# A change to a kernel

A Trainium2 kernel in raw Bass. Each change is traced through the code before it is run; then its result is given, and at the end why.

## The inputs

From the reference program:

~~~python
kernel_name = 'mk_macaron_d1_jaxref_r8_bceeae'
_drawn_inputs = setup_inputs
def setup_inputs(seed: int=0):
    np.random.seed(seed)
    _w = jnp.asarray
    def _L0_attn_setup():
        import jax, jax.numpy as jnp
        import numpy as np
        B, S, E, H = (2, 256, 128, 16)
        D = E // H
        key = jax.random.key(seed)
        ks = jax.random.split(key, 5)
        return {'hidden_states': jax.random.normal(ks[0], (B, S, E), dtype=jnp.float32), 'c_attn_w': jax.random.normal(ks[1], (E, 3 * E), dtype=jnp.float32) * 0.02, 'c_attn_b': jax.random.normal(ks[2], (3 * E,), dtype=jnp.float32) * 0.02, 'c_proj_w': jax.random.normal(ks[3], (E, E), dtype=jnp.float32) * 0.02, 'c_proj_b': jax.random.normal(ks[4], (E,), dtype=jnp.float32) * 0.02}
    _L0_attn_in = _L0_attn_setup()
    def _L0_ffn_setup():
        import jax, jax.numpy as jnp
        import numpy as np
        H, I, E_ROUTED, TOP_K = (128, 352, 7, 2)
        B, S = (4, 256)
        def _expert(h, g, u, d):
            return jnp.einsum('...i,hi->...h', jax.nn.silu(h @ g.T) * (h @ u.T), d)
        key = jax.random.key(seed)
        ks = jax.random.split(key, 10)
        sc = 0.02
        return {'x': jax.random.normal(ks[0], (B, S, H), dtype=jnp.float32), 'sg': jax.random.normal(ks[1], (I, H), dtype=jnp.float32) * sc, 'su': jax.random.normal(ks[2], (I, H), dtype=jnp.float32) * sc, 'sd': jax.random.normal(ks[3], (H, I), dtype=jnp.float32) * sc, 'rg': jax.random.normal(ks[4], (E_ROUTED, I, H), dtype=jnp.float32) * sc, 'ru': jax.random.normal(ks[5], (E_ROUTED, I, H), dtype=jnp.float32) * sc, 'rd': jax.random.normal(ks[6], (E_ROUTED, H, I), dtype=jnp.float32) * sc, 'wr': jax.random.normal(ks[7], (E_ROUTED, H), dtype=jnp.float32) * sc, 'rb': jnp.zeros((E_ROUTED,), dtype=jnp.float32)}
    _L0_ffn_in = _L0_ffn_setup()
    _d = {'L0_attn_hidden_states': _L0_attn_in['hidden_states'], 'L0_attn_c_attn_w': _L0_attn_in['c_attn_w'], 'L0_attn_c_attn_b': _L0_attn_in['c_attn_b'], 'L0_attn_c_proj_w': _L0_attn_in['c_proj_w'], 'L0_attn_c_proj_b': _L0_attn_in['c_proj_b'], 'L0_ffn_sg': _L0_ffn_in['sg'], 'L0_ffn_su': _L0_ffn_in['su'], 'L0_ffn_sd': _L0_ffn_in['sd'], 'L0_ffn_rg': _L0_ffn_in['rg'], 'L0_ffn_ru': _L0_ffn_in['ru'], 'L0_ffn_rd': _L0_ffn_in['rd'], 'L0_ffn_wr': _L0_ffn_in['wr'], 'L0_ffn_rb': _L0_ffn_in['rb']}
    _x0 = _d['L0_attn_hidden_states']
    _d['L0_attn_hidden_states'] = jax.random.normal(jax.random.fold_in(jax.random.key(seed), 1), (2, 1024, 128), dtype=_x0.dtype)
    del _x0
    return _d
def setup_inputs(seed=0):
    import zlib
    import numpy as np
    out = dict(_drawn_inputs(seed))
    spreads = {'L0_ffn_rb': (0.0, 0.8)}
    factors = {'L0_attn_c_attn_w': 8.0,
     'L0_attn_c_attn_b': 8.0,
     'L0_attn_c_proj_w': 8.0,
     'L0_attn_c_proj_b': 2.77,
     'L0_ffn_sg': 5.527,
     'L0_ffn_su': 5.253,
     'L0_ffn_sd': 5.278,
     'L0_ffn_rg': 8.0,
     'L0_ffn_ru': 8.0,
     'L0_ffn_rd': 8.0,
     'L0_ffn_wr': 8.0}
    for name, (base, spread) in spreads.items():
        noise = np.random.default_rng([zlib.crc32(name.encode()), seed]).standard_normal(out[name].shape)
        drawn = base * np.exp(spread * noise) if base else spread * noise
        out[name] = jnp.asarray(drawn.astype(out[name].dtype))
    for name, factor in factors.items():
        out[name] = (out[name] * factor).astype(out[name].dtype)
    return out
~~~

## The kernel

This version passes the check below. Parts that the changes do not touch are left out, as marked.

~~~python
from contextlib import ExitStack
import numpy as np
import concourse.bass as bass
from concourse import mybir
F32 = mybir.dt.float32
F32R = mybir.dt.float32r
BF16 = mybir.dt.bfloat16
ALU = mybir.AluOpType
ACT = mybir.ActivationFunctionType
AX = mybir.AxisListType
P = 128
BATCH, SEQ, EMB = 2, 1024, 128
HEADS, HDIM = 16, 8
TOKENS = BATCH * SEQ
TT = TOKENS // P
CHUNK = 512
NCH = TOKENS // CHUNK
TPC = CHUNK // P
HID, ROUTED = 352, 7
EXPERTS = ROUTED + 1
LN_EPS = 1e-5
SCALE = 1.0 / float(np.sqrt(HDIM))
MASKED = -1e30
GROUPS = BATCH * HEADS // 4
GPB = GROUPS // BATCH
KT = SEQ // P
NGATE = 8
def at(start, n):
    return slice(start, start + n) if isinstance(start, int) else bass.ds(start, n)
HT = [(0, P), (P, P), (2 * P, HID - 2 * P)]
GH, GL, UH, UL, DN = 0, HID, 2 * HID, 3 * HID, 4 * HID
WCOLS = 4 * HID + 3 * EMB
ACOLS = 3 * P
NJ = (2 * TOKENS + ROUTED * (P - 1)) // P
SPAN = 2 * TT
SPARES = TOKENS + NJ * P
HALF = TT // 2
PARTS = [(0, HALF), (HALF, TT)]
WHOLE = -(-(SEQ * 2 - ROUTED * (P - 1)) // P)
LISTS = [(0, WHOLE), (WHOLE, NJ - WHOLE)]
FIRST = (2 * SEQ + ROUTED * (P - 1)) // P
SEGS = 2 * ROUTED
REGION = TOKENS + P
EXTRA = NJ - 2 * TOKENS // P
SORTED = ROUTED * REGION + (EXTRA + 1) * P
FILLS = 2
BATCHES = [(0, 2), (2, 4), (6, 4), (10, 2), (12, 2)] + [(j, 4) for j in range(14, NJ, 4)]
assert sum(n for _, n in BATCHES) == NJ and {WHOLE, FIRST} <= {j for j, _ in BATCHES}
BATCH_OF = [b for b, (_, n) in enumerate(BATCHES) for _ in range(n)]
BEFORE = (TT, 11)
JOBS = [[("s", t) for t in range(b)] + [("r", j) for j in range(NJ)] + [("s", t) for t in range(b, TT)]
        for b in BEFORE]
NQ = NJ + TT
def shared_done(f, c):
    return max(q + 1 for q, (kind, t) in enumerate(JOBS[f]) if kind == "s" and t // TPC == c)
def n_bank(k, c):
    return (N_BANKS, MID_N_BANK, LATE_N_BANK)[k][c]
ONE_AT = (13, 9)
ONE_AT_AGAIN = (46, NQ)
ONE_UP = (NQ, NQ)
def at_bank(f, q):
    return AT_BANKS[q % 2 if ONE_AT[f] <= q < ONE_AT_AGAIN[f] else 0]
def up_bank(f, q):
    return q % 2 if q < ONE_UP[f] else 0
def batch_at(f, step):
    for b, (j, _) in enumerate(BATCHES):
        if step == BEFORE[f] + j - min(2 if f else max(b, 1), 1 if j == WHOLE else 2):
            return b
    return None
# ... lines 70 to 77 stand in the diff
ID, CODE = EMB, EMB + 1
def ring_count(f, ring, j):
    return 16 * (f * len(range(j % ring, NJ, ring)) + j // ring + 1)
HEAD_ROWS = P // 4
def maxima():
    whole = [[(i, 0, TPC)] for i in range(TPC, KT)]
    diagonal = [[(3, 0, 4)], [(7, 4, 4)], [(2, 0, 3)], [(6, 4, 3)], [(1, 0, 2), (5, 4, 2)], [(0, 0, 1), (4, 4, 1)]]
    kinds = whole + diagonal
    return [(kinds[k], j) for k in MAX_ORDER for j in range(4)]
MAX_ORDER = (1, 2, 0, 3, 6, 7, 8, 4, 5, 9)
MAXES = maxima()
NMAX = len(MAXES)
PER_HEAD = 2
def masked(n):
    i, k0, nb = MAXES[n][0][0]
    return k0 + nb == i + 1
PRODUCTS = [(0, 0), (1, 0), (3, 0), (2, 0)] + [(0, 1), (1, 1), (2, 1), (3, 1), (4, 1), (5, 1), (7, 1), (6, 1)]
NPV = len(PRODUCTS)
HALF_DONE = [TPC, NPV]
def query_range(kt, half):
    return max(kt * P, half * CHUNK), (half + 1) * CHUNK
def width(kt, half):
    q0, q1 = query_range(kt, half)
    return q1 - q0
STRIPS = [[0], [1, 2], [3], [4], [5], [6], [7], [8], [9, 10], [11]]
STRIP_OF = [w for w, products in enumerate(STRIPS) for _ in products]
UNITS = [(w, j) for w in range(len(STRIPS)) for j in range(4)]
NU = len(UNITS)
DIAGONAL = [PRODUCTS.index((kt, kt // TPC)) for kt in range(KT)]
MASK_ORDER = sorted(range(KT), key=lambda kt: DIAGONAL[kt])
def strip_width(w):
    return sum(width(*PRODUCTS[n]) for n in STRIPS[w])
def units_for(n):
    return 4 * (STRIP_OF[n] + 1)
PROBS = 4 * CHUNK
WIDE = [w for w in range(len(STRIPS)) if strip_width(w) == CHUNK]
NARROW = [w for w in range(len(STRIPS)) if strip_width(w) < CHUNK]
def freed_by(w):
    at, among, ring = (WIDE.index(w), WIDE, PROBS // CHUNK) if w in WIDE else (NARROW.index(w), NARROW, len(NARROW))
    before = among[(at - ring) % len(among)]
    return STRIPS[before][-1] + 1 - (NPV if at < ring else 0)
NARROW_WIDTH = CHUNK // 2
FREED_BY = [freed_by(w) for w in range(len(STRIPS))]
AHEAD = 12
LEAD = 22
MT_LATER = 3
OUT_AT = (10, 24)
def ring_of_body(nxt, nxt2):
    a = [("max", 1, n) for n in range(LEAD, NMAX)] if nxt else []
    b = [("max", 2, n) for n in range(LEAD)] if nxt2 else []
    ring = a[:OUT_AT[0]] + [("out", -1, 1)] + a[OUT_AT[0]:] + b[:MT_LATER]
    if nxt:
        ring += [("mrow", 1, 0), ("mrow", 1, 1)]
    ring += b[MT_LATER:]
    ring.insert(min(len(ring), OUT_AT[1]), ("out", 0, 0))
    return ring
RING_PROLOGUE = [("max", 0, n) for n in range(NMAX)] + [("max", 1, 0), ("mrow", 0, 0), ("mrow", 0, 1)] + \
                [("max", 1, n) for n in range(1, LEAD)]
LOOPED = GROUPS - 2
LOOP3 = LOOPED // 3
LOOP, LAST_BUT_ONE, LAST = 0, 1, 2
RINGS = [ring_of_body(True, True), ring_of_body(True, False), ring_of_body(False, False)]
ORDERS = ['KKRUURKaKKURRUURaKKKURRURUaaKKRURURKKRURUaKKUURRKKURURKKUURRRURaRUUURRRRURRUaRURRUUaURRUaUURRaRURURUKaKURRUKKRRUUKKaURRU', 'KKRUURKaKKURRUURaKKKURRURUaaKKRURURKKRURUaKKUURRKKURURKKUURRuauuuRRRuuauEuuauEuauuauuEuauuuEuauu', 'RuuauuEuauuEuEaauuuuEauuuuuuuEauuuRuuauuuauaaaaEW']
RINGN = len(RINGS[LOOP])
RING0 = [len(RING_PROLOGUE), len(RING_PROLOGUE), len(RING_PROLOGUE) + len(RINGS[LAST_BUT_ONE]) - RINGN]
RING_END = RING0[LAST] + RINGN * (GROUPS - 1) + len(RINGS[LAST])
def count(p, u, each, more):
    return p * (3 * each) + (u * each + more)
def loads(p, u, d):
    return p + ((u + d) // 3 + 1)
G_BANK, U_BANK, Y_BANK, Z_BANK, R_BANK = (0, 2), (1, 3), 4, 6, 7
AT_BANKS = (5, 7)
N_BANKS = (5, 4, 6, 6)
RING, SLOTS, O_BANK, END_BANK = (2, 5, 7, 3), (0, 1, 4), 6, 5
MID_N_BANK, Q_BANK, V_BANK = (7, 6, 0, 1), (7, 6, 6, 4), (6, 4, 0, 1)
WEIGHTS = [(w, slice(0, 1)) for w in ("g", "u")] + \
          [(w, slice(x0, x1)) for w in ("g", "u") for x0, x1 in ((1, 4), (4, EXPERTS))]
SHARED_WEIGHTS = 2
ROUTED_WEIGHTS = list(range(SHARED_WEIGHTS, len(WEIGHTS)))
RING_LAST = RING0[LAST] + RINGN * (GROUPS - 1)
# ... lines 158 to 171 left out
def place_memory(K, ctx):
# ... lines 173 to 176 left out
    K.z_dram = [K.nc.dram_tensor(f"z_rows{f}", (SORTED, ROW), F32, kind="Internal").ap() for f in range(2)]
    K.y_dram = [K.nc.dram_tensor(f"y_rows{f}", (SPARES + 2 * TOKENS, EMB), F32, kind="Internal").ap() for f in range(2)]
    K.q_dram = K.nc.dram_tensor("q_stack", (GROUPS * 4, 32, SEQ), F32, kind="Internal").ap()
    K.k_dram = K.nc.dram_tensor("k_stack", (GROUPS * 4, 32, SEQ), F32, kind="Internal").ap()
    K.out_tiles = K.result.rearrange("b (t p) e -> p (b t) e", p=P)
    K.x = sb("x", [P, TT, EMB])
    with ExitStack() as s:
        K.wall = sb("wall", [P, EXPERTS * WCOLS], F32R, scope=s)
    K.wall_f = sb("wall_f", [P, EXPERTS * WCOLS])
    K.small = {}
    for w in ("q", "v", "p"):
        for part in ("h", "l"):
            K.small[w + part] = sb(f"w{w}_{part}", [P, EMB], F32R)
    K.rw = sb("rw", [P, 2 * NGATE], F32R)
    K.ident = sb("ident", [P, P])
    K.ident_b = sb("ident_b", [P, P], BF16)
    K.mask_b = sb("mask_b", [P, P], BF16)
    K.b_q = sb("b_q", [P, 1])
    K.b_k = sb("b_k", [P, 1])
    K.b_qk = sb("b_qk", [P, 1])
    K.b_v = sb("b_v", [P, EMB])
    K.b_p = sb("b_p", [P, EMB])
    K.rb_row = sb("rb_row", [P, NGATE])
    K.rank = sb("rank", [P, NGATE])
    K.rank_i = sb("rank_i", [P, NGATE], mybir.dt.int32)
    K.lane_i = sb("lane_i", [P, 1], mybir.dt.int32)
    K.lane = sb("lane", [P, 1])
    K.stats = sb("stats", [P, NCH, TPC, 6])
    K.mv = sb("mv", [P, NCH, TPC, 2])
    K.var_e = sb("var_e", [P, NCH, TPC])
    K.half_neg = sb("half_neg", [P, TPC])
    K.rstd = sb("rstd", [P, NCH, TPC])
    K.mr_neg = sb("mr_neg", [P, NCH, TPC])
    K.z0 = sb("z0", [P, TPC, EMB])
    K.before_b = sb("before_b", [P, P], BF16)
    K.ones_b = sb("ones_b", [P, P], BF16)
    K.tile0 = sb("tile0", [P, NJ])
    K.ids = sb("ids", [P, TT])
    K.again = sb("again", [P, NGATE, TT])
    K.zero = sb("zero", [P, ROW])
    K.w = sb("w", [P, 2, TT])
    K.region = sb("region", [P, NGATE])
    K.spare = sb("spare", [P, NJ])
    K.rows_at = sb("rows_at", [P, NJ], mybir.dt.int32)
    K.d_run = sb("d_run", [P, NGATE * TT])
    K.d_cnt = sb("d_cnt", [P, N_CNT, NGATE])
    K.d_used = sb("d_used", [P, 1 + NGATE])
    K.pad_at = sb("pad_at", [P, ROUTED], mybir.dt.int32)
    K.to_row = sb("to_row", [P, NJ], mybir.dt.int32)
    K.slots = sb("slots", [P, SPAN], mybir.dt.int32)
    K.e_row = sb("e_row", [P, NJ])
    K.id_row = sb("id_row", [P, NJ])
    K.w_at = sb("w_at", [P, NJ], mybir.dt.int32)
# ... lines 230 to 291 left out
        K.zrow[1] = sb("zrow_late", [P, TT, ROW], scope=s)
    zrows = [[rows[:, c * TPC:(c + 1) * TPC, 0:EMB] for c in range(NCH)] for rows in K.zrow]
    K.z = [zrows[0], [K.z0[:, :, :], z1[:, :, :]] * 2, zrows[1]]
# ... lines 295 to 297 left out
    K.yc = [(yc0, yc1)[c // 2][:, c % 2] for c in range(NCH)]
# ... lines 299 to 305 left out
    K.q_f, K.q_h, K.q_l = ([early_q[:, c % 2, :] if c < 2 else late_q[:, c % 2, :] for c in range(NCH)]
                           for early_q, late_q in ((q_f0, q_f1), (q_h0, q_h1), (q_l0, q_l1)))
    with ExitStack() as s:
        K.o_all = sb("o_all", [P, GROUPS + 1, KT, 32], scope=s)
        K.probs = sb("probs", [P, 4 * PROBS], scope=s)
        K.vg = sb("vg", [P, KT, 4, 32], scope=s)
        K.queries = [None, None, sb("queries2", [P, SEQ], F32R, scope=s)]
        K.ot = sb("ot", [P, 2, CHUNK], scope=s)
        K.queries[0] = sb("queries0", [P, SEQ], F32R, scope=s)
        K.v_all = sb("v_all", [P, GROUPS, KT, 32], scope=s)
        K.queries[1] = sb("queries1", [P, SEQ], F32R, scope=s)
        K.rsum = sb("rsum", [P, 16, 1], scope=s)
        K.mxp = sb("mxp", [P, 4, KT, PER_HEAD], scope=s)
        K.nmax = sb("nmax", [P, 4, KT], scope=s)
        K.mm_hl = sb("mm_hl", [P, 2, 4, KT], F32R, scope=s)
        K.m_rows = sb("m_rows", [64, P], F32R, scope=s)
    K.psum = ctx.enter_context(K.nc.psum_tensor("psum", [P, 8, CHUNK], F32))
    K.ld = {n: sem(f"ld_{n}") for n in ("shared", "g", "u", "d", "small", "bias", "const", "out")}
    K.ld_x = [sem(f"ld_x{c}") for c in range(3)]
    K.passed = sem("passed")
    K.consts = sem("consts")
    K.w_hi, K.w_lo, K.w_lo_shared = sem("w_hi"), sem("w_lo"), sem("w_lo_shared")
    K.sw_hi, K.sw_lo = sem("sw_hi"), sem("sw_lo")
    K.padded, K.blank, K.padded0 = sem("padded"), sem("blank"), sem("act_padded")
    K.wiped, K.ranked = sem("wiped"), sem("ranked")
    K.NS = [{n: sem(f"n{k}_{n}") for n in
                  ("mv", "rstd", "mr", "z", "tr", "hi", "lo")} for k in range(3)]
    K.RS = {n: sem(f"r_{n}") for n in ROUTE_STEPS}
    K.FF = [{n: sem(f"f{k}_{n}") for n in
                 ("up", "silu", "act", "tr", "at", "down", "yev", "ids", "zt", "zhi", "zlo", "mix", "weighted")} for k in range(2)]
    K.z_sc = [sem(f"z_sc{h}") for h in range(2)]
    K.spares, K.given = sem("spares"), sem("given")
    K.numbered, K.rows_known = sem("numbered"), sem("rows_known")
    K.blank_rows = [sem(f"blank_rows{f}") for f in range(2)]
    K.z_ld = [sem(f"z_ld{b}") for b in range(len(BATCHES))]
    K.y_st = [sem(f"y_st{v}") for v in range(RING_Y)]
    K.y_ld = [sem(f"y_ld{c}") for c in range(NCH)]
    K.consts2 = sem("consts2")
    K.rested, K.rests = sem("rested"), 0
    K.A = {n: sem(f"a_{n}") for n in
            ("qk", "q", "qf", "qh", "ql", "v", "vev", "vb",
             "ring", "taken", "mm", "sp", "ex", "mk", "pv", "oev", "vg", "ready", "nm", "rs", "og", "otr", "oh", "ol", "op", "bp", "xup")}
    K.q_st = [sem(f"q_st{c}") for c in range(NCH)]
    K.q_first = sem("q_first")
    K.k_st = [sem(f"k_st{c}") for c in range(NCH)]
    K.ld_k = [sem(f"ld_k{u}") for u in range(3)]
    K.ld_r = [sem(f"ld_r{u}") for u in range(3)]
# ... lines 353 to 356 left out
def bank(K, n):
    return K.psum[:, n, :]
# ... lines 359 to 366 left out
def norm_sums_dve(K, k, c):
    e, v = K.nc.vector, norm_place(k, c)
    if k == 1:
        e.wait_ge(K.FF[0]["mix"], 2 * (c + 1))
# ... lines 371 to 477 left out
    e.tensor_tensor(r_log, r_log, logits[:, :, NGATE:], ALU.add).then_inc(s["step"], 1)
# ... lines 479 to 490 left out
        e.tensor_reduce(r_m, r_log, AX.X, ALU.max).then_inc(s["step"], 1)
# ... lines 492 to 674 left out
        zh, zl = K.zs_h[:, b % 2, cols], K.zs_l[:, b % 2, cols]
    if q >= ONE_UP[f]:
        e.wait_ge(s["act"], q)
    elif q >= 2:
        e.wait_ge(s["act"], q - 1)
    if f == 1 and q == 0:
        e.wait_ge(K.RS["slot"], routed(f, 0, "slot", 1))
    if f == 1 and q == 1:
        e.wait_ge(K.A["taken"], RING_END)
    for hi, lo, b in ((GH, GL, G_BANK[up_bank(f, q)]), (UH, UL, U_BANK[up_bank(f, q)])):
        dst = bank(K, b)[:, 0:HID]
        e.matmul(dst, zh, weight(K.wall, base, hi, HID), start=True, stop=False)
        e.matmul(dst, zh, weight(K.wall, base, lo, HID), start=False, stop=False)
        ins = e.matmul(dst, zl, weight(K.wall, base, hi, HID), start=False, stop=True)
    ins.then_inc(s["up"], 1)
def act_tr_pe(K, f, q):
    e, s = K.nc.tensor, K.FF[f]
    if q == 0:
        e.wait_ge(K.padded0, f + 1)
    if q == 0 and f == 0:
        e.wait_ge(K.sw_lo, 3)
    if q >= 2:
        e.wait_ge(s["at"], q - 1 if ONE_AT[f] < q < ONE_AT_AGAIN[f] else q)
    elif q:
        e.wait_ge(s["at"], q)
    if q == ONE_AT[f]:
        e.wait_ge(K.RS["slot"], routed(f, 1, "slot", 1))
    for _ in range(TR_AWAKE.get((f, q), 0)):
        busy_pe(K, bank(K, at_bank(f, q)))
    e.wait_ge(s["act"], q + 1)
    for k in range(3):
        ins = e.transpose(bank(K, at_bank(f, q))[:, k * P:(k + 1) * P], K.act[:, q % 2, k * P:(k + 1) * P], K.ident[:, :])
    ins.then_inc(s["tr"], 1)
LAST_ROUTED = BEFORE[1] + NJ - 1
def down_pe(K, f, q, base):
    e, s = K.nc.tensor, K.FF[f]
    if f == 0 and q == 0:
        e.wait_ge(K.ld["shared"], 16 * 3)
    elif f == 0 and q == BEFORE[f]:
        e.wait_ge(K.ld["d"], 16)
    e.wait_ge(s["at"], q + 1)
    e.wait_ge(s["yev"], q)
    for k in range(3):
        ins = e.matmul(bank(K, Y_BANK)[:, 0:EMB], K.at[:, q % 2, k * P:(k + 1) * P], weight(K.wall_f, base, DN + k * EMB, EMB),
                       start=(k == 0), stop=(k == 2), skip_group_check=True)
    ins.then_inc(s["down"], 1)
def rows_loaded(f, b):
    return 16 * (f + 1) * BATCHES[b][1]
def rows_tr_pe(K, f, b):
    e, s = K.nc.tensor, K.FF[f]
    if f == 0 and b == 0:
        e.wait_ge(K.w_lo, len(ROUTED_WEIGHTS))
    if b:
        e.wait_ge(s["zlo"], b)
    j0, n = BATCHES[b]
    if batch_late(f, b):
        for _ in range(ROWS_AWAKE[f]):
            busy_pe(K, bank(K, Z_BANK))
    e.wait_ge(K.z_ld[b], rows_loaded(f, b))
    for j in range(j0, j0 + n):
        ins = e.transpose(bank(K, Z_BANK)[:, (j - j0) * P:(j - j0 + 1) * P], rows_of(K, slice(j, j + 1))[:, 0, 0:EMB], K.ident[:, :])
    ins.then_inc(s["zt"], 1)
def load_place(K, f, j):
    if j in (0, WHOLE):
        K.nc.tensor.wait_ge(K.RS["at"], routed(f, 0 if j == 0 else 1, "at", 8))
    _, got = K.nc.values_load_multi_w_load_instructions(
        K.w_at[0:1, j:j + 1], engines=(mybir.EngineType.PE,), min_val=0, max_val=(ROUTED - 1) * WCOLS,
        skip_runtime_bounds_check_because="the number of a routed expert times a constant")
    return got[0]
def ffn_pe(K, f):
    e, bases = K.nc.tensor, {}
    for step in range(NQ + 2):
        if f == 0 and step == 0:
            e.wait_ge(K.w_lo_shared, SHARED_WEIGHTS)
        for what, c in (FRONT_PE if f == 0 else TAIL_PE).get(step, ()):
            late_pe(K, f, what, c)
        b = batch_at(f, step)
        if b is not None and not batch_late(f, b):
            rows_tr_pe(K, f, b)
        if step < NQ:
# ... lines 755 to 761 stand in the diff
            late_pe(K, f, what, c)
        if 0 <= step - 1 < NQ:
            act_tr_pe(K, f, step - 1)
        if step >= 2 and (f, step - 2) != (1, LAST_ROUTED):
            down_pe(K, f, step - 2, bases.get(step - 2, 0))
        if (f, step - 1) == (1, LAST_ROUTED):
            down_pe(K, f, step - 1, bases[step - 1])
        if batch_late(f, b):
            rows_tr_pe(K, f, b)
def silu_of(K, f, q):
    return K.v_all[:, 0:2, :, :].rearrange("p g t m -> p (g t m)")[:, 0:HID] if (f, q) == (1, 0) else K.silu[:, q % 2, :]
def silu_act(K, f, q):
    e, s = K.nc.scalar, K.FF[f]
    e.wait_ge(s["up"], q + 1)
    e.activation(silu_of(K, f, q), bank(K, G_BANK[up_bank(f, q)])[:, 0:HID], ACT.Silu).then_inc(s["silu"], 1)
def at_act(K, f, q):
    e, s = K.nc.scalar, K.FF[f]
    e.wait_ge(s["tr"], q + 1)
    if q >= 2:
        e.wait_ge(s["down"], q - 1)
    e.copy(K.at[:, q % 2, :], bank(K, at_bank(f, q))[:, 0:ACOLS]).then_inc(s["at"], 1)
def rows_hi_act(K, f, b):
    e, s = K.nc.scalar, K.FF[f]
    j0, n = BATCHES[b]
    e.wait_ge(s["zt"], b + 1)
    if b >= 2:
        e.wait_ge(s["up"], BEFORE[f] + BATCHES[b - 1][0])
    e.copy(K.zs_h[:, b % 2, 0:n * P], bank(K, Z_BANK)[:, 0:n * P]).then_inc(s["zhi"], 1)
def ffn_act(K, f):
    for step in range(NQ + 1):
        for what, c in TAIL_ACT.get(step, ()) if f == 1 else ():
            late_act(K, f, what, c)
        b = batch_at(f, step)
        if b is not None and not batch_late(f, b):
            rows_hi_act(K, f, b)
        if step < NQ and (f == 0 or step > 0):
            silu_act(K, f, step)
        for what, c in BETWEEN_ACT[f].get(step, ()):
            late_act(K, f, what, c)
        if step >= 1:
            at_act(K, f, step - 1)
        if batch_late(f, b):
            rows_hi_act(K, f, b)
        for what, c in BEHIND_ACT[f].get(step, ()):
            late_act(K, f, what, c)
def act_dve(K, f, q):
    e, s = K.nc.vector, K.FF[f]
    e.wait_ge(s["silu"], q + 1)
    if q >= 2:
        e.wait_ge(s["tr"], q - 1)
    act, silu, up = K.act[:, q % 2, 0:HID], silu_of(K, f, q), bank(K, U_BANK[up_bank(f, q)])[:, 0:HID]
    e.tensor_tensor(act, silu, up, ALU.mult).then_inc(s["act"], 1)
def rows_ids_dve(K, f, b):
    e, s = K.nc.vector, K.FF[f]
    j0, n = BATCHES[b]
    e.wait_ge(K.z_ld[b], rows_loaded(f, b))
    js = slice(j0, j0 + n)
    if j0 in (0, WHOLE):
        e.wait_ge(K.RS["at"], routed(f, 0 if b == 0 else 1, "at", 8))
    e.tensor_tensor(K.id_row[:, js], rows_of(K, js)[:, :, CODE], K.e_row[:, js], ALU.not_equal).then_inc(s["ids"], 1)
    e.wait_ge(s["ids"], 3 * b + 1)
    e.scalar_tensor_tensor(K.id_row[:, js], K.id_row[:, js], float(TOKENS), rows_of(K, js)[:, :, ID], ALU.mult, ALU.add)\
     .then_inc(s["ids"], 1)
    e.wait_ge(s["ids"], 3 * b + 2)
    e.tensor_tensor(K.to_row[:, js], K.id_row[:, js], K.spare[:, js], ALU.max).then_inc(s["ids"], 1)
def rows_lo_dve(K, f, b):
    e, s = K.nc.vector, K.FF[f]
    n = BATCHES[b][1] * P
    e.wait_ge(s["zhi"], b + 1)
    e.tensor_tensor(K.zs_l[:, b % 2, 0:n], bank(K, Z_BANK)[:, 0:n], K.zs_h[:, b % 2, 0:n].bitcast(F32), ALU.subtract)\
     .then_inc(s["zlo"], 1)
def yev_dve(K, f, q):
    e, s = K.nc.vector, K.FF[f]
    kind, n = JOBS[f][q]
    e.wait_ge(s["down"], q + 1)
    if kind == "r":
        if n >= RING_Y:
            e.wait_ge(K.y_st[n % RING_Y], ring_count(f, RING_Y, n - RING_Y))
        e.tensor_copy(K.ys[:, n % RING_Y, :], bank(K, Y_BANK)[:, 0:EMB]).then_inc(s["yev"], 1)
    else:
        e.scalar_tensor_tensor(K.x[:, n, :], bank(K, Y_BANK)[:, 0:EMB], 0.5, K.x[:, n, :], ALU.mult, ALU.add).then_inc(s["yev"], 1)
def mix_dve(K, f, c):
# ... lines 844 to 852 left out
    ins.then_inc(s["mix"], 1)
def mix_rest_dve(K, f, c):
    e, s = K.nc.vector, K.FF[f]
    x = K.x[:, c * TPC:(c + 1) * TPC, :]
    e.wait_ge(s["mix"], 2 * c + 1)
    e.wait_ge(s["weighted"], c + 1)
    e.tensor_tensor(x, x, K.yc[c][:, 1, :, :], ALU.add).then_inc(s["mix"], 1)
# ... lines 860 to 867 left out
def last_mix_dve(K, c, r):
# ... lines 869 to 872 left out
    if c == 2 and r == 1:
        e.wait_ge(s["mix"], 2 * c + 1)
# ... lines 875 to 877 left out
    ins.then_inc(s["mix"], 1)
# ... lines 879 to 886 left out
def last_sum_dve(K, c, r):
    e, x = K.nc.vector, K.x[:, c * TPC:(c + 1) * TPC, :]
    e.wait_ge(K.FF[1]["mix"], 2 * c + 1)
    e.wait_ge(K.FF[1]["weighted"], c)
    e.tensor_tensor(x, x, K.yc[c][:, r, :, :], ALU.add).then_inc(K.FF[1]["mix"], 1)
# ... lines 892 to 900 left out
def add_both_pool(K, c):
    e, x = K.nc.gpsimd, K.x[:, c * TPC:(c + 1) * TPC, :]
    e.wait_ge(K.FF[0]["yev"], shared_done(0, c))
    for r in range(2):
        e.wait_ge(K.ranked, 2 * (c - 2) + r + 1)
        if r == 1:
            e.wait_ge(K.FF[0]["mix"], 2 * c + 1)
        e.tensor_tensor(x, x, K.yc[c][:, r, :, :], ALU.add).then_inc(K.FF[0]["mix"], 1)
# ... lines 909 to 913 left out
def ffn_dve(K, f):
    for step in range(NQ + 2):
# ... lines 916 to 932 left out
        for what, c in BEHIND_DVE[f].get(step, ()):
# ... lines 934 to 988 left out
def rows_load_sp(K, f):
    e, known = K.nc.sync, []
    for b, (j0, n) in enumerate(BATCHES):
# ... lines 992 to 1011 left out
        for j, row in zip(range(j0, j0 + n), rows):
# ... lines 1013 to 1031 left out
def store_out(K, c):
    K.nc.sync.wait_ge(K.FF[1]["mix"], 2 * (c + 1))
# ... lines 1034 to 1067 left out
def start_act(K):
    e = K.nc.scalar
    e.dma_start(K.nat_attn[:, :], K.attn_w).then_inc(K.ld["small"], 16)
    e.dma_start(K.nat_proj[:, :], K.proj_w).then_inc(K.ld["small"], 16)
    e.wait_ge(K.padded, 2)
    e.dma_start(K.nat_route[:, 0:ROUTED], K.route_w).then_inc(K.ld["small"], 16)
# ... lines 1074 to 1133 left out
def wipe_pool(K, u, part):
    e, n = K.nc.gpsimd, SEQ // 2
    if (u, part) == (0, 0):
        e.wait_ge(K.w_lo, len(ROUTED_WEIGHTS))
# ... lines 1138 to 1141 left out
def query_weights_pe(K):
    e = K.nc.tensor
    e.wait_ge(K.ld["small"], 16 * N_SMALL)
# ... lines 1145 to 1150 left out
def router_weights_act(K):
    e = K.nc.scalar
    e.wait_ge(K.ld["small"], 16 * N_SMALL)
    e.wait_ge(K.padded, 1)
    e.copy(K.rw[:, 0:NGATE], K.nat_route[:, :]).then_inc(K.sw_hi, 1)
def small_weights_act(K):
    e = K.nc.scalar
    for w, src in small_sources(K):
        e.copy(K.small[w + "h"][:, :], src).then_inc(K.sw_hi, 1)
def query_weights_act(K):
    e = K.nc.scalar
    e.wait_ge(K.A["qk"], 1)
    e.copy(K.small["qh"][:, :], bank(K, AT_BANKS[0])[:, 0:EMB]).then_inc(K.sw_hi, 1)
# ... lines 1164 to 1170 left out
def weights_hi_act(K, m):
    e, w = K.nc.scalar, WEIGHTS[m][0]
    src, hi, _ = weights_of(K, m)
    if m < SHARED_WEIGHTS:
        e.wait_ge(K.ld["shared"], 16 * 3)
    else:
        e.wait_ge(K.ld[w], 16)
    e.copy(hi, src).then_inc(K.w_hi, 1)
# ... lines 1179 to 1182 left out
def weights_lo_pool(K, m):
    e, (src, hi, lo) = K.nc.gpsimd, weights_of(K, m)
    e.wait_ge(K.w_hi, m + 1)
    e.tensor_tensor(lo, src, hi.bitcast(F32), ALU.subtract).then_inc(K.w_lo_shared, 1)
# ... lines 1187 to 1191 left out
def query_weights_dve(K):
    e = K.nc.vector
    e.wait_ge(K.sw_hi, 4)
    e.tensor_tensor(K.small["ql"][:, :], bank(K, AT_BANKS[0])[:, 0:EMB], K.small["qh"][:, :].bitcast(F32), ALU.subtract)\
     .then_inc(K.sw_lo, 1)
    e.tensor_tensor(K.b_qk[:, :], bank(K, AT_BANKS[0])[:, EMB:EMB + 1], K.b_k[:, :], ALU.add).then_inc(K.sw_lo, 1)
def weights_small_dve(K):
    for w, src in small_sources(K):
        K.nc.vector.tensor_tensor(K.small[w + "l"][:, :], src, K.small[w + "h"][:, :].bitcast(F32), ALU.subtract)\
# ... lines 1201 to 1205 left out
def v_pe(K, c):
# ... lines 1207 to 1213 left out
    for t in range(TPC):
        tc = slice(c * CHUNK + t * P, c * CHUNK + (t + 1) * P)
        ins = three(K, e, bank(K, V_BANK[c])[:, t * P:(t + 1) * P], (K.zt_h[1][:, tc], K.zt_l[1][:, tc]),
                    (K.small["vh"][:, :], K.small["vl"][:, :]))
    ins.then_inc(K.A["v"], 1)
def q_pe(K, c):
# ... lines 1220 to 1223 left out
    three(K, e, bank(K, Q_BANK[c]), (K.small["qh"][:, :], K.small["ql"][:, :]), (K.zt_h[1][:, cols], K.zt_l[1][:, cols]))\
# ... lines 1225 to 1388 left out
def awake_pe(K, p, u, n):
    K.nc.tensor.wait_ge(K.A["ex"], count(p, u, NU, min(n - 2, NU)))
    busy_pe(K, slot(K, u, 0, n))
# ... lines 1392 to 1394 left out
def busy_pe(K, dst):
    for _ in range(2):
        full_pe(K, dst)
SECOND_PE = {0: (("v", 0), ("v", 1)), 26: (("n_tr", 2),), 30: (("n_tr", 3),), 31: (("q", 2),), 32: (("v", 2),),
             34: (("q", 3),), 36: (("v", 3),)}
SECOND_DVE = {18: (("n_stats", 2),), 21: (("n_mr", 2), ("n_stats", 3)), 23: (("n_mr", 3),), 28: (("n_lo", 2),), 32: (("n_lo", 3),)}
# ... lines 1401 to 1602 left out
def attn_sp(K):
# ... lines 1604 to 1618 left out
    queries_sp(K, 1, (4, HEADS))
    e.wait_ge(K.FF[0]["mix"], 4)
    keys_load(K, 0, 0, 1)
    e.wait_ge(K.q_st[1], 16 * 3)
    queries_load(K, 0, 0, 1)
    rows_load(K, 0, 0, 0, [RING_PROLOGUE.index(("mrow", 0, n)) for n in range(2)])
    for c in range(NCH // 2, NCH):
        queries_sp(K, c)
    for c in range(NCH // 2, NCH):
        e.wait_ge(K.k_st[c], 16 * 3)
        e.wait_ge(K.q_st[c], 16 * 3)
    for p in range(LOOP3):
        for u in range(3):
            sp_body(K, p, u, LOOP)
    sp_body(K, LOOP3, 0, LAST_BUT_ONE)
def proj_tr_pe(K, c):
    e, u = K.nc.tensor, c % 2
    if c < 2:
        e.wait_ge(K.A["taken"], RING_LAST + c + 1 - len(RING))
    else:
        e.wait_ge(K.A["ol"], c - 1)
    e.wait_ge(K.A["og"], c + 1)
    for t in range(TPC):
        ins = e.transpose(bank(K, PT_BANK[c])[:, t * P:(t + 1) * P], K.ao_f[:, u, t * P:(t + 1) * P], K.ident[:, :])
    ins.then_inc(K.A["otr"], 1)
def proj_mm(K, c):
    e, u = K.nc.tensor, c % 2
    e.wait_ge(K.A["ol"], c + 1)
    for t in range(TPC):
        tc = slice(t * P, (t + 1) * P)
        ins = three(K, e, bank(K, PM_BANK[c])[:, tc], (K.ao_h[:, u, tc], K.ao_l[:, u, tc]), (K.small["ph"][:, :], K.small["pl"][:, :]))
    ins.then_inc(K.A["op"], 1)
def gather_act(K, c):
    e, b, u = K.nc.scalar, c // 2, c % 2
    if c == 0:
        e.wait_ge(K.A["taken"], RING0[LAST_BUT_ONE] + RINGN * (GROUPS - 2))
    if c == 2:
        e.wait_ge(K.A["taken"], RING_END)
    elif c == 3:
        e.wait_ge(K.A["taken"], RING_END + 1)
    if c >= 2:
        e.wait_ge(K.A["otr"], c - 1)
    src = K.o_all[:, 1 + b * GPB:1 + (b + 1) * GPB, TPC * (c % 2):TPC * (c % 2) + TPC, :]
    e.copy(K.ao_f[:, u, :].rearrange("p (t g m) -> p g t m", g=GPB, m=32), src).then_inc(K.A["og"], 1)
def proj_act(K, c):
    e, u = K.nc.scalar, c % 2
    e.wait_ge(K.A["otr"], c + 1)
    if c >= 2:
        e.wait_ge(K.A["op"], c - 1)
    e.copy(K.ao_h[:, u, :], bank(K, PT_BANK[c])).then_inc(K.A["oh"], 1)
def proj_lo_dve(K, c):
    e, u = K.nc.vector, c % 2
    e.wait_ge(K.A["oh"], c + 1)
    e.tensor_tensor(K.ao_l[:, u, :], bank(K, PT_BANK[c]), K.ao_h[:, u, :].bitcast(F32), ALU.subtract).then_inc(K.A["ol"], 1)
def proj_x_dve(K, c):
    e = K.nc.vector
    e.wait_ge(K.A["op"], c + 1)
    xc = K.x[:, c * TPC:(c + 1) * TPC, :]
    e.tensor_tensor(xc, xc, bank(K, PM_BANK[c]).rearrange("p (t e) -> p t e", e=EMB), ALU.add).then_inc(K.A["xup"], 1)
def proj_bias_pool(K, c):
    xc = K.x[:, c * TPC:(c + 1) * TPC, :]
    K.nc.gpsimd.tensor_tensor(xc, xc, K.b_p[:, :].unsqueeze(1).to_broadcast([P, TPC, EMB]), ALU.add)\
     .then_inc(K.A["bp"], 1)
EARLY_PE = [(), (("proj_tr", 0), ("proj_tr", 1), ("proj", 0), ("proj", 1)),
            (("norm_tr", 0), ("norm_tr", 1), ("logits", 0), ("logits", 1), ("places", 0), ("up", 0))]
OEV_BEHIND = [((0, 18), (1, 10)), ((0, 18), (1, 10)), ((0, 18), (0, 39))]
EARLY_ACT = {(LAST_BUT_ONE, 0, 15): (("gather", 0),), (LAST_BUT_ONE, 0, 20): (("gather", 1),),
             (LAST_BUT_ONE, 0, 36): (("proj", 0),), (LAST_BUT_ONE, 0, 39): (("proj", 1),),
             (LAST, 0, 15): (("norm_hi", 0),), (LAST, 0, 19): (("norm_hi", 1),), (LAST, 0, 39): (("table", 0),)}
EARLY_DVE = {(LAST_BUT_ONE, len(RINGS[LAST_BUT_ONE]) - 1): (("proj_lo", 0), ("proj_lo", 1)),
             (LAST, 0): (("x", 0), ("stats", 0), ("x", 1), ("stats", 1), ("mr", 0), ("mr", 1), ("z", 0), ("z", 1)),
             (LAST, 1): (("norm_lo", 0), ("norm_lo", 1), ("router", (0, 0)), ("router", (0, 1)), ("places", 0),
                         ("segments", 0), ("lists", (0, 0)), ("lists", (0, 1)), ("lists", (0, 2)), ("lists", (0, 3)))}
FRONT_PE = {10: (("places", 1),), 47: (("n_tr", 0),), 48: (("q", 0),), 49: (("n_tr", 1),), 50: (("q", 1),)}
BETWEEN_ACT = [{0: (("query", 0),), 1: (("hi0", 2),), 4: (("hi0", 3),), 48: (("q", 0),), 50: (("q", 1),)}, {}]
BEHIND_ACT = [{3: (("z0", 3),), **{step: (("weights", m),) for step, m in zip((1, 5, 7, 9), ROUTED_WEIGHTS)},
               20: (("tanh", 0),), 42: (("weigh", 0),), 44: (("weigh", 1),), 45: (("n_z", 0),), 46: (("n_hi", 0),),
               47: (("n_z", 1),), 48: (("n_hi", 1),)},
              {2: (("z", 2),), 3: (("norm_hi", 2), ("norm_hi", 3)), 20: (("tanh", 0),), 39: (("weigh", 0),), 41: (("weigh", 1),), 52: (("results", 1),)}]
FRONT_DVE = {0: (("router", (0, 0)), ("router", (0, 1))), 1: (("places", 0), ("var0", 3)), 3: (("mr0", 3),), 4: (("segments", 0),),
# ... lines 1699 to 1705 stand in the diff
               10: (("lists", (1, 1)),), 11: (("lists", (1, 2)),), 12: (("lists", (1, 3)),), 22: (("weights", 0),),
               39: (("mix_first", 0),), 40: (("mix_rest", 0),), 41: (("mix_first", 1),), 42: (("mix_rest", 1),), 54: (("last_mix", (2, 0)), ("last_mix", (2, 1)))}]
FRONT_POOL = {25: 0, 27: 1}
TAIL_PE = {2: (("proj", 2), ("proj", 3)), 4: (("norm_tr", 2), ("norm_tr", 3))}
BETWEEN_PE = [{0: (("query", 0), ("places", 0)), 1: (("tr0", 2),), 3: (("logits0", 2),), 4: (("tr0", 3),), 5: (("logits0", 3),)}, {1: (("proj_tr", 2), ("proj_tr", 3)), 4: (("logits", 2), ("logits", 3)), 6: (("places", 1),)}]
BETWEEN_DVE = [{1: (("lo0", 2),), 4: (("lo0", 3),)}, {4: (("router", (1, 0)), ("router", (1, 1))), 6: (("places", 1),)}]
TAIL_ACT = {0: (("gather", 2), ("silu", 0), ("gather", 3), ("proj", 2), ("proj", 3))}
def late_pe(K, f, step, c):
    if step == "proj_tr":
        proj_tr_pe(K, c)
    elif step == "proj":
        proj_mm(K, c)
    elif step == "norm_tr":
        norm_tr_pe(K, 2, c)
    elif step == "logits":
        logits_pe(K, 1, 2, c)
    elif step == "places":
        places_pe(K, f, c)
    elif step == "up":
        K.nc.tensor.wait_ge(K.A["ex"], count(LOOP3, 1, NU, NU))
        up_pe(K, f, c, 0)
    elif step == "query":
        query_weights_pe(K)
    elif step == "tr0":
        norm_tr_pe(K, 0, c)
    elif step == "logits0":
        logits_pe(K, 0, 0, c)
    elif step == "n_tr":
        norm_tr_pe(K, 1, c)
    elif step == "q":
        q_pe(K, c)
    else:
        v_pe(K, c)
def late_act(K, f, step, c):
    if step == "gather":
        gather_act(K, c)
    elif step == "proj":
        proj_act(K, c)
    elif step == "norm_hi":
        norm_hi_act(K, 2, c)
    elif step == "z":
        norm_z_act(K, 2, c)
    elif step == "query":
        query_weights_act(K)
    elif step == "hi0":
        norm_hi_act(K, 0, c)
    elif step == "z0":
        norm_z_act(K, 0, c)
    elif step == "weights":
        weights_hi_act(K, c)
    elif step == "tanh":
        weights_tanh_act(K, f)
    elif step == "results":
        results_load(K, K.nc.scalar, f, c, (1,))
    elif step == "silu":
        silu_act(K, f, c)
    elif step == "table":
        K.nc.scalar.activation(K.silu[:, 0, 0:TPC], K.half_neg[:, :], ACT.Silu)
    elif step == "weigh":
        weigh_act(K, f, c)
    elif step == "n_z":
        norm_z_act(K, 1, c)
    elif step == "n_hi":
        norm_hi_act(K, 1, c)
    elif step == "q":
        q_act(K, c)
    else:
        v_act(K, c)
def late_dve(K, f, step, c):
    if step == "proj_lo":
        proj_lo_dve(K, c)
    elif step == "x":
        K.nc.vector.wait_ge(K.A["bp"], c + 1)
        proj_x_dve(K, c)
    elif step == "stats":
        K.nc.vector.wait_ge(K.A["xup"], c + 1)
        norm_stats_dve(K, 2, c)
    elif step == "sums":
        K.nc.vector.wait_ge(K.A["xup"], c + 1)
        norm_sums_dve(K, 2, c)
# ... lines 1786 to 1789 left out
    elif step == "lo0":
        norm_lo_dve(K, 0, c)
    elif step == "var0":
        norm_var_dve(K, 0, c)
    elif step == "mr0":
        norm_mr_dve(K, 0, c)
    elif step == "query":
        query_weights_dve(K)
    elif step == "small":
        weights_small_dve(K)
    elif step == "weights_lo":
        weights_lo_dve(K, c)
    elif step == "norm_lo":
        norm_lo_dve(K, 2, c)
    elif step == "router":
        router_dve(K, f, *c)
    elif step == "places":
        places_dve(K, f, c)
    elif step == "lists":
        lists_dve(K, f, *c)
    elif step == "segments":
        segments_dve(K, f, c)
    elif step == "weights":
        weights_dve(K, f)
    elif step == "mix":
        mix_dve(K, f, c)
        mix_rest_dve(K, f, c)
    elif step == "last_mix":
        last_mix_dve(K, *c)
    elif step == "mix_first":
        mix_dve(K, f, c)
    elif step == "mix_rest":
        mix_rest_dve(K, f, c)
    elif step == "n_stats":
        norm_stats_dve(K, 1, c)
    elif step == "n_mr":
        norm_mr_dve(K, 1, c)
    elif step == "mr":
        norm_mr_dve(K, 2, c)
    elif step == "n_lo":
        norm_lo_dve(K, 1, c)
    else:
        q_dve(K, c)
def build(nc, tokens, attn_w, attn_b, proj_w, proj_b, gate_s, up_s, down_s, gate_r, up_r, down_r,
          route_w, route_b, result):
    K = Chip()
    K.nc, K.tokens, K.result = nc, tokens, result
    K.attn_w, K.attn_b, K.proj_w, K.proj_b = attn_w, attn_b, proj_w, proj_b
    K.gate_s, K.up_s, K.down_s = gate_s, up_s, down_s
    K.gate_r, K.up_r, K.down_r = gate_r, up_r, down_r
    K.route_w, K.route_b = route_w, route_b
    with ExitStack() as ctx:
        place_memory(K, ctx)
        block = ctx.enter_context(K.nc.Block())
        @block.sync
        def _(e):
            start_sp(K)
            rows_load_sp(K, 0)
            results_load(K, e, 0, 0, (0, 1))
            attn_sp(K)
            rows_load_sp(K, 1)
            ffn_sp(K)
        @block.tensor
        def _(e):
            e.wait_ge(K.consts, 1)
            e.wait_ge(K.consts2, 1)
            for _ in range(WARM):
                busy_pe(K, bank(K, G_BANK[0]))
            e.wait_ge(K.consts, N_CONST)
            norm_tr_pe(K, 0, 0)
            norm_tr_pe(K, 0, 1)
            busy_pe(K, bank(K, G_BANK[0]))
            busy_pe(K, bank(K, G_BANK[0]))
            logits_pe(K, 0, 0, 0)
            logits_pe(K, 0, 0, 1)
            ffn_pe(K, 0)
            attn_pe(K)
            ffn_pe(K, 1)
        @block.scalar
        def _(e):
# ... lines 1870 to 1879 stand in the diff
            results_load(K, e, 0, 1, (0, 1))
            v_act(K, 0)
            v_act(K, 1)
            weigh_both_act(K, 2)
            weigh_both_act(K, 3)
            norm_z_act(K, 1, 2)
            norm_hi_act(K, 1, 2)
            norm_z_act(K, 1, 3)
            norm_hi_act(K, 1, 3)
            q_act(K, 2)
            keys_store(K, e, 2)
            q_act(K, 3)
            keys_store(K, e, 3)
            v_act(K, 2)
            v_act(K, 3)
            attn_act(K)
            ffn_act(K, 1)
            last_weigh_act(K, 3, 0)
        @block.gpsimd
        def _(e):
# ... lines 1900 to 1908 stand in the diff
            e.wait_ge(K.NS[1]["z"], 2)
            proj_bias_pool(K, 0)
            proj_bias_pool(K, 1)
            v_bias_pool(K, 0)
            v_bias_pool(K, 1)
            add_both_pool(K, 2)
            add_both_pool(K, 3)
            norm_rstd_pool(K, 1, 2)
            norm_rstd_pool(K, 1, 3)
            outputs_pool(K)
            q_rest_pool(K, 2)
            q_rest_pool(K, 3)
            v_bias_pool(K, 2)
            v_bias_pool(K, 3)
            attn_pool(K)
            sort_part_pool(K, 1, 0, LAST_POOL.count("s"), 4)
            pad_pool(K, 1)
            sort_part_pool(K, 1, 0, 4, 8)
            norm_rstd_pool(K, 2, 2)
            sort_part_pool(K, 1, 0, 8, 9)
            norm_rstd_pool(K, 2, 3)
            ids_pool(K, 1, 1)
            sort_part_pool(K, 1, 0, 9)
            sort_part_pool(K, 1, 1)
            scatters_pool(K, 1)
        @block.vector
        def _(e):
            for c in range(2):
                e.wait_ge(K.ld_x[c], 16)
                norm_stats_dve(K, 0, c)
            norm_mr_dve(K, 0, 0)
            e.wait_ge(K.ld_x[2], 16)
            norm_sums_dve(K, 0, 2)
            norm_z_dve(K, 0, 1)
            weights_first_dve(K)
            norm_var_dve(K, 0, 2)
            norm_lo_dve(K, 0, 0)
            norm_lo_dve(K, 0, 1)
            norm_mr_dve(K, 0, 2)
            norm_sums_dve(K, 0, 3)
            ffn_dve(K, 0)
            attn_dve(K)
            ffn_dve(K, 1)
            last_mix_dve(K, 3, 1)
            last_sum_dve(K, 3, 0)
_INS = ["attn_hidden_states", "attn_c_attn_w", "attn_c_attn_b", "attn_c_proj_w", "attn_c_proj_b",
        "ffn_sg", "ffn_su", "ffn_sd", "ffn_rg", "ffn_ru", "ffn_rd", "ffn_wr", "ffn_rb"]
def laid_out(name, a):
    if name == "attn_c_attn_w":
        a = np.concatenate([a[:, 0:EMB].T, a[:, EMB:2 * EMB].T, a[:, 2 * EMB:]], axis=1)
    elif name in ("ffn_sg", "ffn_su", "ffn_wr"):
        a = a.T
    elif name in ("ffn_rg", "ffn_ru"):
        a = a.transpose(2, 0, 1)
    elif name in ("ffn_sd", "ffn_rd"):
        rows = np.moveaxis(a.reshape(-1, EMB, HID), -1, 0)
        padded = np.concatenate([rows, np.zeros_like(rows[0:3 * P - HID])])
        a = padded.reshape(3, P, -1, EMB).transpose(1, 2, 0, 3).reshape(P, -1, 3 * EMB)
        a = a[:, 0, :] if name == "ffn_sd" else a
    return np.ascontiguousarray(a)
def kernel(**inputs):
    import concourse.bacc as bacc
    from concourse.bass_utils import run_bass_kernel_spmd
    nc = bacc.Bacc("TRN2", target_bir_lowering=False, num_devices=1)
    arrays, args = {}, []
    for name in _INS:
        a = laid_out(name, inputs["L0_" + name])
        arrays["in_" + name] = a
        args.append(nc.dram_tensor("in_" + name, a.shape, mybir.dt.from_np(a.dtype), kind="ExternalInput").ap())
    out = nc.dram_tensor("out", (BATCH, SEQ, EMB), F32, kind="ExternalOutput").ap()
    build(nc, *args, out)
    r = run_bass_kernel_spmd(nc, [arrays], core_ids=[0])
    return r.results[0]["out"]
~~~

## The check

Each version is built for the chip and then run in the instruction-level simulator with its race detector on. The run must end, and the outputs must be finite and agree with the reference within bounds. A version can fail by a data race, a semaphore race, a deadlock, NaN or inf, wrong values, a read of memory that it has not written, or a refusal by the build. The simulator fills memory that was never written with NaN and refuses most reads of bytes that still belong to an earlier tile. The race detector takes semaphore waits and drains, with what follows from them, as order. Queue order serves between TensorE's matmuls and transposes, except in the row-tile case below; on another engine it does not order a compute instruction's write after an earlier compute instruction's read, whatever the distance. It also counts as data races, when nothing orders them, two engines on one PSUM bank and 32-partition quadrant, reads included; two matmuls from different row tiles of one tiling mode into one bank and quadrant; and two Pool instructions in which different Q7 cores both read or both write the same 16 partitions, the cores being counted from each operand's start partition. A wait on an engine's compute instruction covers its earlier compute instructions. Most reads of SBUF or PSUM bytes last written under another tensor's name are refused, padding included.

## Change 1, to the kernel above

~~~diff
--- before.py
+++ after.py
@@ -70,8 +70,8 @@
 def batch_late(f, b):
     return b is not None and BATCHES[b][0] == WHOLE
 WARM = 5
-AWAKE = [{0: 2, 1: 1}, {}]
-ROWS_AWAKE = (2, 0)
+AWAKE = [{0: 2, 1: 1, 9: 1, 11: 1}, {}]
+ROWS_AWAKE = (2, 3)
 TR_AWAKE = {(0, 43): 3}
 RING_Y = 8
 ROW = EMB + 2
@@ -755,7 +755,7 @@
             if f == 0 or step > 0:
                 up_pe(K, f, step, bases.get(step, 0))
             for _ in range(AWAKE[f].get(step, 0)):
-                busy_pe(K, bank(K, Y_BANK))
+                busy_pe(K, bank(K, Z_BANK if step > 1 else Y_BANK))
             if JOBS[f][step + 1:step + 2] and JOBS[f][step + 1][0] == "r":
                 bases[step + 1] = load_place(K, f, JOBS[f][step + 1][1])
         for what, c in BETWEEN_PE[f].get(step, ()):
@@ -1699,7 +1699,7 @@
              5: (("lists", (0, 0)), ("lists", (0, 1))), 6: (("lists", (0, 2)), ("lists", (0, 3))),
              7: (("router", (1, 0)),), 8: (("router", (1, 1)),), 10: (("places", 1),), 14: (("segments", 1),),
              15: (("lists", (1, 0)),), 16: (("lists", (1, 1)),), 17: (("lists", (1, 2)),), 18: (("lists", (1, 3)),)}
-BEHIND_DVE = [{0: (("query", 0),), **{step: (("weights_lo", m),) for step, m in zip((3, 6, 12, 13), ROUTED_WEIGHTS)}, 19: (("small", 0),), 22: (("weights", 0),), 42: (("mix", 0),), 43: (("n_stats", 0),), 44: (("mix", 1),), 45: (("n_mr", 0), ("n_stats", 1)),
+BEHIND_DVE = [{0: (("query", 0),), **{step: (("weights_lo", m),) for step, m in zip((3, 6, 12, 13), ROUTED_WEIGHTS)}, 19: (("small", 0),), 22: (("weights", 0),), 42: (("mix", 0),), 43: (("n_stats", 0),), 44: (("n_mr", 0), ("mix", 1)), 45: (("n_stats", 1),),
                46: (("n_mr", 1), ("n_lo", 0)), 48: (("q_lo", 0), ("n_lo", 1)), 50: (("q_lo", 1),)},
               {0: (("proj_lo", 2), ("proj_lo", 3)), 1: (("x", 2), ("stats", 2), ("x", 3), ("sums", 3), ("mr", 2), ("var", 3)), 2: (("z", 3),),
                3: (("norm_lo", 2), ("norm_lo", 3)), 8: (("segments", 1),), 9: (("lists", (1, 0)),),
@@ -1870,10 +1870,10 @@
             start_act(K)
             norm_z_act(K, 0, 0)
             router_weights_act(K)
-            weights_hi_act(K, 0)
             norm_hi_act(K, 0, 0)
             norm_hi_act(K, 0, 1)
-            weights_hi_act(K, 1)
+            for m in range(SHARED_WEIGHTS):
+                weights_hi_act(K, m)
             small_weights_act(K)
             norm_z_act(K, 0, 2)
             ffn_act(K, 0)
@@ -1900,9 +1900,9 @@
             start_pool(K)
             norm_rstd_pool(K, 0, 0)
             norm_rstd_pool(K, 0, 1)
-            weights_lo_pool(K, 0)
             norm_rstd_pool(K, 0, 2)
-            weights_lo_pool(K, 1)
+            for m in range(SHARED_WEIGHTS):
+                weights_lo_pool(K, m)
             sort_part_pool(K, 0, 0)
             sort_part_pool(K, 0, 1)
             scatters_pool(K, 0)
~~~

### Trace

**1. The diff, hunk by hunk.**
- `AWAKE[0]` gains steps 9 and 11, one `busy_pe` each. `ROWS_AWAKE` goes from (2, 0) to (2, 3), so `rows_tr_pe` for f=1 makes three `busy_pe` calls into bank 6 on the late batch.
- In `ffn_pe` the dummy destination becomes Z_BANK (6) for step > 1 and stays Y_BANK (4) at steps 0 and 1.
- `BEHIND_DVE[0]`: `n_mr 0` moves from step 45 to step 44, ahead of `mix 1`. It touches `mr_neg`, `NS[1]["rstd"]` and `NS[1]["mr"]`.
- Scalar queue: `weights_hi_act(0)` moves behind `norm_hi_act(0,0)` and `(0,1)` (`w_hi`, `NS[0]["hi"]`, banks 5 and 4).
- Pool queue: `weights_lo_pool(0)` moves behind `norm_rstd_pool(0,2)` (`w_lo_shared`, `NS[0]["rstd"]`).

**2. Who else holds bank 6 in f=0 before step 9?** `N_BANKS = (5, 4, 6, 6)`, so `norm_tr` of chunks 2 and 3 writes it at PE steps 1 and 4 ("tr0"). `hi0 3` on ScalarE and `lo0 3` on VectorE read it, both between jobs at step 4. The first rows batch is j=0 with BEFORE 16 and min(1, 2)=1, so it comes at step 15. The busy calls at 9 and 11 fall between these uses.

**3. Could the busy matmul of step 9 meet a read by `lo0 3` or `hi0 3`?** `up_pe(K, 0, 9)` runs first. `ONE_UP[0]` is NQ = 38+16 = 54, so the branch is `elif q >= 2: e.wait_ge(s["act"], q - 1)`, which is act >= 8. The eighth increment is `act_dve` of q=7, which VectorE issues after its step 4, so the wait covers `norm_lo_dve(0,3)`. For ScalarE, `act_tr_pe(7)` in PE step 8 waited `at` >= 7. That is `at_act(6)`, issued in ScalarE step 7, behind `hi0 3` of step 4. Both readers are finished before the write. Step 11 has the same cover with larger counts.

**4. Does another matrix result live in bank 6 at steps 10 and 11?** `("places", 1)` is issued at PE step 10. The body of `places_pe` is left out. The printed guard `if q == ONE_AT[f]: e.wait_ge(K.RS["slot"], routed(f, 1, "slot", 1))` stands at q=13, exactly where `at_bank` first yields bank 7, and `R_BANK` is 7. The places of chunk pair 1 therefore live in bank 7. `query` uses bank 5, up uses banks 0 and 1, and down uses 4. Nothing printed puts routing data in bank 6.

**5. Is an accumulation group open in bank 6, or in a bank the dummy clears?** By the Trainium skill's PSUM page, a first matmul clears bits over its own bank and quadrants only. At step 9 bank 6 holds only finished transposes. The groups of `up_pe` are closed with stop=True and sit in banks 0 and 1. When batch 0 arrives at step 15 its transposes overwrite the bank from the same TensorE queue, whose matmuls complete in program order. The first batch has no `zlo` wait, but after step 11 only TensorE has touched bank 6.

**6. The three busy calls for f=1.** WHOLE = ceil((2048 − 889)/128) = 10, which is batch b=3. In f=1 it comes at step 11+10−1 = 20. `if b: e.wait_ge(s["zlo"], b)` stands ahead of the busy loop: zlo >= 3 means `rows_lo_dve` of b=2 has read the bank, and that waited `zhi` >= 3, so ScalarE's read is finished too. The late norms of chunks 2 and 3 (steps 4 to 6) and attention's O_BANK 6 lie before batch 0 of f=1 (step 9), whose transposes already took the bank. After the busy calls come the transposes, then `zt` is incremented and the readers follow. No reader can run in between, because rows_hi waits zt >= 4.

**7. Are the operands of `full_pe` alive in f=1?** Its body is left out. It already runs after only the `consts` and `consts2` waits in WARM, again at (0, 43), and through `awake_pe` inside attention while the scoped buffers are reused. The small constants `ones_b`, `ident_b` and `before_b` are allocated without a scope. The residual doubt is a moving operand under a reused name, which no printed line indicates.

**8. `n_mr 0` ahead of `mix 1`: can VectorE block?** `norm_mr_dve(1,0)` needs rstd from Pool, which needs the stats of chunk 0, issued by VectorE at step 43. `FRONT_POOL = {25: 0, 27: 1}` seems to set Pool's place: beside routed job 25, q = 16+25 = 41. The loop of NQ+2 steps puts `yev` of q=41 at VectorE step 43, before the wait at 44. Chunk 1 has the same distance: job 27, q=43, yev at step 45, `n_mr 1` at 46. Even if Pool scatters job 25 first, its input is already issued. Nothing there needs `mix 1`: chunk 0 is complete through `mix 0` at step 42.

**9. Does the move disturb counts or data?** The order among norm instructions stays stats 0, mr 0, stats 1, mr 1, so the `mv`, `rstd` and `mr` totals keep their sequence. `mix 1` writes x of chunk 1 only; `mr` works on chunk 0 columns of mv and rstd. `n_stats 1` still follows `mix 1`. The reader `n_z 0` on ScalarE (step 45) now only gets its input sooner.

**10. Scalar reorder: can a cycle form?** `norm_hi_act(0,0)` and `(0,1)` need transposes 0 and 1. Those need z 0 (ScalarE `norm_z_act(0,0)`, earlier) and z 1 (`norm_z_dve(0,1)`, which VectorE issues before `weights_first_dve`). The two transposes use banks 5 and 4 and come back to back. So even if `weights_first_dve`, left out, waited on a ScalarE weight copy, ScalarE gets there. `router_weights_act` stays in front. `w_hi` still rises 1, 2 in order of m, and each call has its own `ld["shared"]` wait, so no read lost a guard.

**11. Pool reorder.** `norm_rstd_pool(0,2)` waits on the variance from `norm_var_dve(0,2)`, behind `weights_first_dve`. Already in the old order it stood before `weights_lo_pool(1)`. Now piece 0 follows it too. PE's consumer is `e.wait_ge(K.w_lo_shared, SHARED_WEIGHTS)`, both pieces, at ffn step 0. The norms of chunks 0 to 2 do not depend on that step. The two pieces write the separate GL and UL columns, all from partition 0, so each Q7 core stays on its own partitions.

**12. Weighing.** No fault is found. The riskiest new access is the busy write to bank 6 at step 9, closed by `e.wait_ge(s["act"], q - 1)` in `up_pe` together with the `at` wait of `act_tr_pe(7)`. What remains open is the hidden `places_pe` bank, `full_pe` operands and Pool's exact place for rstd; the printed guards all point to safety. The forecast is a pass.

Verdict before the run: it passes the check (chance of passing: 86 in 100).

### Result

The version passed the check. It also gave the right result on a Trainium2 chip.

## Why change 1 passed

A near version failed with a data race:

~~~text
PsumBankConflict: PSUM bank conflict (core 0): DVE READ(psum) and the earlier PE WRITE(psum) both use PSUM bank 4, partitions 0-31, and nothing orders them: the earlier instruction is PE instruction #179 and engine DVE is only synchronized with PE instructions through #171.
Prior Instruction I-1121 :  PE Matmult out=[dt.float32@psum_set+2048:[[4096, 128], [1, 512]]] in=[dt.bfloat16@ident_b_set:[[128, 128], [0, 4], [1, 128]], dt.bfloat16@ones_b_set:[[128, 128], [1, 128]]] start_tensor_calc=True stop_tensor_calc=True tile_size=(128, 128) tile_position=(0, 0) 
[cut]
~~~

From that version to this one:

~~~diff
--- before.py
+++ after.py
@@ -756,5 +756,5 @@
                 up_pe(K, f, step, bases.get(step, 0))
             for _ in range(AWAKE[f].get(step, 0)):
-                busy_pe(K, bank(K, Y_BANK))
+                busy_pe(K, bank(K, Z_BANK if step > 1 else Y_BANK))
             if JOBS[f][step + 1:step + 2] and JOBS[f][step + 1][0] == "r":
                 bases[step + 1] = load_place(K, f, JOBS[f][step + 1][1])
~~~

The easiest break is a dummy matmul landing in a bank that another engine still reads. In the near version the calls at steps 9 and 11 wrote `Y_BANK`, bank 4. At step 9 `down_pe(7)`, with its `e.wait_ge(s["yev"], q)`, is issued only later in the step. Ahead of the dummies, `up_pe` waits `act` >= 8, and nothing there waits for the seventh `yev`. So `yev_dve` of q=6 may still be reading bank 4.

The message gives a DVE read and PE write #179 on bank 4, with DVE synchronized only through #171. Likely #171 ends `down_pe(6)`: six `up_pe` matmuls and two `full_pe` matmuls then reach #179. The message names neither the reader nor the step, and step 11 has the same shape.

The differing line, `bank(K, Z_BANK if step > 1 else Y_BANK)`, sends these dummies to bank 6. Its last readers, `hi0` and `lo0` of chunk 3 at step 4, are covered by the `at` >= 7 wait at PE step 8 and `act` >= 8 at step 9. The first rows batch comes at step 15. Steps 0 and 1 keep bank 4, as in the kernel that passed before; no `yev_dve` reads it there, because the first `down_pe` is at step 2.

The deciding rule, in both the PSUM page and the message, is that engines sharing a bank and quadrant need an order.

The trace in hindsight. The forecast was right. Steps 2 and 3 decided it, closing bank 6 with the `act` and `at` waits.
- Steps 4 and 5: "up uses banks 0 and 1" is false; q=9 and q=11 use banks 2 and 3, since `up_bank` gives q % 2.
- Step 6: "late norms of chunks 2 and 3 (steps 4 to 6)" is false for ScalarE and VectorE, whose `norm_hi` and `norm_lo` stand at step 3.
- Step 11: "norms of chunks 0 to 2 do not depend on that step" is false for chunk 2, whose `tr0` follows at PE step 1.

Step 4's routing bank, step 8's Pool position and step 11's variance wait rested on left-out lines. The message confirms step 7's operands `ident_b` and `ones_b`; the pass closes the other doubts for the checker.

To carry over. When keep-busy matmuls are added inside a pipelined loop, list the readers of their target PSUM bank and check that a wait issued before the dummy covers the last one; a wait carried by a later matmul of the same step does not protect it.
